# A change to a kernel

A Trainium2 kernel in raw Bass. Each change is traced through the code before it is run; then its result is given, and at the end why.

## The inputs

The reference program's inputs, by name, type and shape:

~~~text
L0_attn_x: float32 [2, 1024, 128]
L0_attn_ln_w: float32 [128]
L0_attn_ln_b: float32 [128]
L0_attn_qkv_w: float32 [384, 128]
L0_attn_qkv_b: float32 [384]
L0_attn_out_w: float32 [128, 128]
L0_attn_out_b: float32 [128]
L0_ffn_w_gate: float32 [352, 128]
L0_ffn_w_up: float32 [352, 128]
L0_ffn_w_down: float32 [128, 352]
L1_attn_gamma: float32 [1, 1, 128]
L1_attn_beta: float32 [1, 1, 128]
L1_attn_w_qkv: float32 [128, 384]
L1_attn_w_out: float32 [128, 128]
L1_attn_b_out: float32 [128]
L1_ffn_router_w: float32 [160, 128]
L1_ffn_expert_bias: float32 [160]
L1_ffn_w_gate: float32 [160, 64, 128]
L1_ffn_w_down: float32 [160, 128, 64]
L1_ffn_w_gate_shared: float32 [64, 128]
L1_ffn_w_down_shared: float32 [128, 64]
~~~

## The kernel

This version passes the check below. Parts that the changes do not touch are left out, as marked.

~~~python
import concourse.bass as bass
from concourse import mybir
from contextlib import ExitStack
F32 = mybir.dt.float32
F32R = mybir.dt.float32r
F16 = mybir.dt.float16
BF16 = mybir.dt.bfloat16
I32 = mybir.dt.int32
ALU = mybir.AluOpType
ACT = mybir.ActivationFunctionType
AX = mybir.AxisListType
P = 128
# ... lines 13 to 16 left out
):
    B, N, D = x.shape
    T = B * N
# ... lines 20 to 23 left out
    CH = 512
    NC = T // CH
    CB = N // CH
# ... lines 27 to 39 left out
    NE, INTER, _ = e_gate.shape
    NP = NE // 2
    ROUTED_SCALE = 2.5
    HALF = T // 2
    NE2 = NE - P
    EPS = 1e-5
    assert D == P and T % CH == 0 and P < NE <= 2 * P and 2 * INTER == P and HD1 * H1 == P
    es = ExitStack()
    with es:
        def sb(name, shape, dt, stack=es):
            return stack.enter_context(nc.sbuf_tensor(name, shape, dt))
        def sem(name):
            return es.enter_context(nc.semaphore(name))
        PS = es.enter_context(nc.psum_tensor("PS", [P, 8, 512], F32))
        def bank(k):
            return PS[:, k, :]
        ident = sb("ident", [P, P], F32)
        ident16 = sb("ident16", [P, P], F16)
        identr = sb("identr", [P, P], F32R)
        X = sb("X", [P, NT, D], F32)
        XN = sb("XN", [P, NT, D], F32)
        Hn = sb("Hn", [P, NT, D], F32)
        HT = sb("HT", [P, T], F32)
        stats = sb("stats", [P, NT, 6], F32)
        mv = sb("mv", [P, NT, 2], F32)
        ve = sb("ve", [P, 2, NT], F32)
        sd = sb("sd", [P, 2, NT], F32)
        ir = sb("ir", [P, 2, NT], F32)
        nt = sb("nt", [P, 2, NT], F32)
        cols = sb("cols", [P, 4], F32)
        qkvb = sb("qkvb", [P, 3 * D], F32)
        outb = sb("outb", [P, D], F32)
        outb1 = sb("outb1", [P, D], F32)
        ebias = sb("ebias", [P, NE], F32)
        qkvbr = sb("qkvbr", [P, 2, 3 * D], F32R)
        ebiasr = sb("ebiasr", [P, 2, NE], F32R)
        w1 = sb("w1", [P, 3 * D], F32)
        wo1 = sb("wo1", [P, D], F32)
        rt_raw = sb("rt_raw", [80, 2, D], F32)
        shg_raw = sb("shg_raw", [INTER, D], F32)
# ... lines 80 to 86 stand in the diff
        rt = sb("rt", [P, 2, GT * 32], F32, ph0)
        rn = sb("rn", [P, 2, GT * 32], F32, ph0)
        rw = sb("rw", [P, GT * 32], F32, ph0)
        V = sb("V", [P, NBH, NB, HG * HD0], F32, ph0)
        QT = sb("QT", [P, NHG, N], F16, ph0)
        KT = sb("KT", [P, NHG, N], F16, ph0)
        KM = sb("KM", [P, 2, HG, N], F16, ph0)
        VS = sb("VS", [P, 2, NB, HG, 32], F32, ph0)
        rden = sb("rden", [P, 2, GT * HG], F32, ph0)
        guT = sb("guT", [P, 2, I0], F32, ph0)
        qy = sb("qy", [P, GT * I0], F32, ph0)
        qe = sb("qe", [P, GT * I0], F32, ph0)
        qs = sb("qs", [P, 128], F32, ph0)
        qi = sb("qi", [P, 128], F32, ph0)
        K4 = sb("K4", [P, 2, GT, H0, 4, HD0], F16, ph0)
        gu_raw = sb("gu_raw", [FP, 2 * FA, D], F32, ph0)
        dn_raw = sb("dn_raw", [P, I0], F32, ph0)
        Gs = sb("Gs", [P, 2, I0], F32, ph0)
        pre = ExitStack()
        qkvw_raw = sb("qkvw_raw", [P, 3, D], F32, pre)
        outw_raw = sb("outw_raw", [P, D], F32, pre)
        QK0 = sb("QK0", [P, 2, GT * 32, HD0], F32, pre)
        pre.close()
        NE_SLOTS = 8
        E = sb("E", [P, NE_SLOTS, 1024], F32, ph0)
        OS = sb("OS", [P, 2, CH], F32, ph0)
        outT = sb("outT", [P, D], F32, ph0)
        AO = sb("AO", [P, B, NB, NHG, HG * HD0], F32, ph0)
        dnT = sb("dnT", [FP, FA, P], F32, ph0)
        pre = ExitStack()
        QK1 = sb("QK1", [P, 2, GT * 32, HD0], F32, pre)
        HL = sb("HL", [P, 2, GT, 2, H0, 2, HD0], F16, pre)
        Q4 = sb("Q4", [P, 2, GT, H0, 4, HD0], F16, pre)
        pre.close()
        HF = sb("HF", [P, NT, I0], F32, ph0)
        hT = sb("hT", [FP, 2, FA, P], F32, ph0)
        aoT = sb("aoT", [P, 2, P], F32, ph0)
        ph0.close()
        QK = [QK0[:, 0], QK0[:, 1], QK1[:, 0], QK1[:, 1]]
        XQ, XQT = Hn, HT
        SQ = [a[:, 0:GT * 32 * HD0].rearrange("p (h d) -> p h d", d=HD0) for a in (qy, qe)]
        ph1 = ExitStack()
        XT = sb("XT", [P, T], F32, ph1)
        XH = sb("XH", [P, T], F32R, ph1)
        XL = sb("XL", [P, T], F32R, ph1)
        EK = sb("EK", [P, B, N], F32, ph1)
        EKt = sb("EKt", [P, NT, P], F32, ph1)
        Q1 = sb("Q1", [P, T], F32, ph1)
        V1 = sb("V1", [P, NT, P], F32, ph1)
        O1 = sb("O1", [P, T], F32, ph1)
        kmax = sb("kmax", [P, B], F32, ph1)
        ksum = sb("ksum", [P, B], F32, ph1)
        krec = sb("krec", [P, B], F32, ph1)
        hmask = sb("hmask", [P, P], F32, ph1)
        ctxs = sb("ctxs", [P, B, P], F32, ph1)
        pr = sb("pr", [P, 2, 2, NE], F32, ph1)
        top = sb("top", [P, 2, 8], F32, ph1)
        rest = sb("rest", [P, 2, NE], F32, ph1)
        tsum = sb("tsum", [P, 2], F32, ph1)
# ... lines 146 to 152 stand in the diff
        wgL = sb("wgL", [P, 2, P], F32R, ph1)
        wdH = sb("wdH", [P, 2, P], F32R, ph1)
        wdL = sb("wdL", [P, 2, P], F32R, ph1)
        SI = sb("SI", [P, 2, CH], F32, ph1)
        HM = sb("HM", [P, 4, CH], F32, ph1)
        HH = sb("HH", [P, 4, CH], F32R, ph1)
        HLo = sb("HLo", [P, 4, CH], F32R, ph1)
        MT = sb("MT", [P, T], F32, ph1)
        ph1.close()
        names = (
            "ident_dve bh_act bl_dve ld_x0 ld_x1 ld_x2 ld_x3 ld_attn ld_ffn ld_l1 consts "
            "wT_pe wT_act var_dve sd_act r1_dve xn_pool h_dve hT_pe hT_act qkv_pe qkv_act qkv_dve ss_dve rt_act qkn_dve k4_act k4_dve sq_act "
            "qkT_pe qkT_act qkT_dve fw_dve fw_pe fw_act xq_dve xqT_pe xqT_dve gu_pe silu_act hf_dve hq_dve "
            "st0_dma st1_dma vs_pool qk_pe exp_act av_pe oc_dve oT_pe ao_dve km_zero "
            "ffT_pe ffT_act ff_pe x1_dve "
            "w2T_pe w2T_act xT_pe xT_act xH_act xL_dve h1_pe h1_act rt_pe pr_act cp_dve ct_pe ct_act "
            "k_pe km_dve ek_act q_pe q_act v_pe v_act ekT_pe ekT_act cx_pe cx_dve o1_pe o1_act "
            "sh_pe sh_act hmask_pool res_pool cws0 cws1 cwl00 cwl01 cwl10 cwl11 wgl0 wgl1 wdl0 wdl1 wg_pe wgh_act wgl_dve "
            "g_pe d_pe s_act m_dve hi_act lo_dve mt_act fo_pe fo_dve stored"
        ).split()
        S = {n: sem(n) for n in names}
        ld_x = [S[f"ld_x{g}"] for g in range(NG)]
        st_dma = [S["st0_dma"], S["st1_dma"]]
        cw_dram = nc.dram_tensor("combine_weights", [NE, T], F32).ap()
        block = es.enter_context(nc.Block())
        x_t = x.rearrange("b n d -> (b n) d").rearrange("(t p) d -> p t d", p=P)
        out_t = out.rearrange("b n d -> (b n) d").rearrange("(t p) d -> p t d", p=P)
        col = lambda a: a.rearrange("(d o) -> d o", o=1)
        eg_v = e_gate.rearrange("(j e) i h -> j (e i) h", e=2)
        ed_v = e_down.rearrange("(j e) h i -> j h e i", e=2)
        def stage_loads(eng, n, s, ready):
            for c in range(HG):
                r = slice(32 * c, 32 * c + 32)
                eng.dma_start(KM[r, s, c, :], KT[r, n, :]).then_inc(ready, 16)
        def load_gate(eng, j, q):
            eng.dma_start(wg_raw[:, q, :], one(eg_v, j, "o p h -> (o p) h")).then_inc(S[f"wgl{q}"], 16)
        def load_down(eng, j, q):
            eng.dma_start(wd_raw[:, q, :].rearrange("p (e i) -> p e i", e=2),
                          one(ed_v, j, "o h e i -> (o h) e i")).then_inc(S[f"wdl{q}"], 16)
        def logits(r):
            return bank(4 + r % 2)[:, 0:2 * NE].rearrange("p (t e) -> p t e", t=2)
        def load_combine(eng, j, q, half):
            c = slice(HALF * half, HALF * half + HALF)
            for e in range(2):
                row = cw_dram[bass.ds(j * 2 + e, 1), c]
                eng.dma_start(CWB[INTER * e:INTER * e + INTER, q, half, :], row.broadcast_to([INTER, HALF]))\
# ... lines 199 to 202 left out
        STEPS = 2 * NC
# ... lines 204 to 212 left out
        def _(sp):
# ... lines 214 to 228 left out
            sp.dma_start(ebias[:, :], expert_bias.partition_broadcast(P)).then_inc(S["ld_l1"], 16)
# ... lines 230 to 234 left out
            sp.wait_ge(S["km_zero"], 1)
            for n in range(NBH):
                b, s, turn = n // NHG, n % 2, n // 2
                if n % NHG == 0:
                    sp.wait_ge(S["qkT_act"], by_act(NB * (b + 1)))
                    sp.wait_ge(S["qkT_dve"], by_dve(NB * (b + 1)))
                if n >= 2:
                    sp.wait_ge(S["qk_pe"], 2 * UNITS * (turn - 1) + UNITS * (s + 1))
                stage_loads(sp, n % NHG, s, st_dma[s])
            sp.wait_ge(S["x1_dve"], NT)
            for q in range(2):
                load_gate(sp, q, q)
                load_down(sp, q, q)
            for half in range(2):
                c = slice(HALF * half, HALF * half + HALF)
                sp.wait_ge(S["ct_act"], NT // 4 * (half + 1))
                sp.dma_start(cw_dram[0:P, c], CWT[:, 0, c]).then_inc(S[f"cws{half}"], 16)
                sp.dma_start(cw_dram[P:NE, c], CWT[0:NE2, 1, c]).then_inc(S[f"cws{half}"], 16)
            for half in range(2):
                sp.wait_ge(S[f"cws{half}"], 32)
                for q in range(2):
                    load_combine(sp, q, q, half)
            with sp.Fori(0, NP // 2 - 1) as i:
                for q in range(2):
                    j = i * 2 + (2 + q)
                    sp.wait_ge(S["wg_pe"], i * 2 + (1 + q))
                    load_gate(sp, j, q)
                    sp.wait_ge(S["m_dve"], i * STEPS + (NC * q + NC // 2))
                    load_combine(sp, j, q, 0)
                    sp.wait_ge(S["wg_pe"], i * 2 + (2 + q))
                    load_down(sp, j, q)
                    sp.wait_ge(S["m_dve"], i * STEPS + (NC * q + NC))
                    load_combine(sp, j, q, 1)
            for g in range(NG):
                sp.wait_ge(S["fo_dve"], g + 1)
                sp.dma_start(out_t[:, GT * g:GT * g + GT, :], X[:, GT * g:GT * g + GT, :]).then_inc(S["stored"], 16)
            sp.wait_ge(S["stored"], 16 * NG)
        @block.gpsimd
        def _(pool):
            nc.gpsimd.memset(ident[:, :], 0.0)
# ... lines 275 to 280 stand in the diff
            nc.gpsimd.memset(VS[:, :, :, :, HD0:HD0 + 1], 1.0)
            def stage_v(n, s):
                nc.gpsimd.tensor_copy(
                    VS[:, s, :, :, 0:HD0],
                    V[:, bass.ds(n, 1), :, :].rearrange("p o k (c d) -> p (o k) c d", c=HG)).then_inc(S["vs_pool"], 1)
            pool.wait_ge(S["qkv_act"], NB)
            pool.drain()
            for s in range(2):
                stage_v(s, s)
            pool.drain()
            for g in range(NG):
                pool.wait_ge(S["r1_dve"], g // CB + 1)
                for t in range(GT * g, GT * g + GT):
                    last = nc.gpsimd.tensor_scalar(XN[:, t, :], X[:, t, :], mv[:, t, 0:1], ir[:, 0, t:t + 1],
                                                   ALU.subtract, ALU.mult)
                last.then_inc(S["xn_pool"], 1)
            pool.wait_ge(S["qkv_act"], NT - GT)
            pool.wait_ge(S["qkv_dve"], GT)
            with pool.Fori(0, NBH // 2 - 1) as i:
                for s in range(2):
                    pool.wait_ge(S["av_pe"], i * (2 * KSTEPS) + (KSTEPS * (s + 1) + 4))
# ... lines 302 to 307 stand in the diff
                last = nc.gpsimd.memset(hmask[r, r], 1.0)
            last.then_inc(S["hmask_pool"], 1)
            pool.drain()
            pool.wait_ge(S["ld_l1"], 16 * 9)
            pool.wait_ge(S["h_dve"], 2 * NG)
            nc.gpsimd.tensor_tensor(X[:, :, :], X[:, :, :], XN[:, :, :], ALU.add)
            pool.drain()
            nc.gpsimd.tensor_tensor(X[:, :, :], X[:, :, :], outb1[:, :].unsqueeze(1).broadcast_to([P, NT, D]),
                                    ALU.add).then_inc(S["res_pool"], 1)
        @block.scalar
        def _(act):
            def copy(dst, src):
                return nc.scalar.activation(dst, src, ACT.Copy)
            def roots(n, tiles):
                act.wait_ge(S["var_dve"], n)
                gs = slice(tiles[0], tiles[-1] + 1)
                nc.scalar.activation(sd[:, :, gs], ve[:, :, gs], ACT.Sqrt).then_inc(S["sd_act"], 1)
            def h_T(g):
                act.wait_ge(S["hT_pe"], g + 1)
                nc.scalar.activation(HT[:, CH * g:CH * g + CH], bank(2 + g % 2), ACT.Identity,
                                     bias=cols[:, 1:2], scale=cols[:, 0:1]).then_inc(S["hT_act"], 1)
            def heads(g):
                for j in range(GT):
                    t = GT * g + j
                    act.wait_ge(S["qkv_pe"], t + 1)
                    src = bank(4 + t % 2)
                    qk = src[:, 0:2 * D].rearrange("p (h d) -> p h d", d=HD0)
                    copy(QK[g][:, 32 * j:32 * j + 32, :], qk)
                    nc.scalar.activation(SQ[g % 2][:, 32 * j:32 * j + 32, :], qk, ACT.Square)
                    copy(V[:, NHG * (t // NB):NHG * (t // NB) + NHG, t % NB, :], src[:, 2 * D:3 * D].rearrange("p (n w) -> p n w", n=NHG))\
                        .then_inc(S["qkv_act"], 1)
            def squares(g):
                act.wait_ge(S["qkv_dve"], GT)
                nc.scalar.activation(SQ[g % 2], QK[g][:, :, :], ACT.Square).then_inc(S["sq_act"], 1)
            roots(1, range(NB))
            act.wait_ge(S["wT_pe"], 1)
            copy(qkvT[:, :], bank(0)[:, 0:3 * D]).then_inc(S["wT_act"], 1)
            act.wait_ge(S["wT_pe"], 2)
            copy(outT[:, :], bank(1)[:, 0:D]).then_inc(S["wT_act"], 1)
            act.wait_ge(S["ld_attn"], 96)
            copy(qkvbr[:, 0, :], qkvb[:, :]).then_inc(S["bh_act"], 1)
# ... lines 349 to 358 left out
            def q_rows(g):
                act.wait_ge(S["qkn_dve"], g + 1)
                for j in range(GT):
                    src = HL[:, g % 2, j, 0, :, :, :].rearrange("p h s d -> p h (s d)")
                    last = copy(Q4[:, g % 2, j, :, :, :].rearrange("p h (u s) d -> p h u (s d)", u=2),
                                src.unsqueeze(2).broadcast_to([P, H0, 2, 2 * HD0]))
                return last
            def k_rows(g):
                for j in range(GT):
                    for part in range(2):
                        src = HL[:, g % 2, j, 1, :, part, :].unsqueeze(2).broadcast_to([P, H0, 2, HD0])
                        last = copy(K4[:, g % 2, j, :, 2 * part:2 * part + 2, :], src)
                return last
            def head_T(g):
                for t in range(GT * g, GT * g + GT, 1 if g == 0 else 2):
                    k = t % NB
                    act.wait_ge(S["qkT_pe"], t + 1)
                    src = bank(6 + t % 2).bitcast(F16).rearrange("p (w n t) -> p w n t", w=2, n=NHG)
                    copy(KT[:, :, P * k:P * k + P], src[:, 1, :, :])
                    copy(QT[:, :, P * k:P * k + P], src[:, 0, :, :]).then_inc(S["qkT_act"], 1)
            def exponentials(b):
                with act.Fori(PAIRS * b, PAIRS * b + PAIRS) as i:
                    for u in range(2 * UNITS):
                        if u % 2 == 0:
                            act.wait_ge(S["av_pe"], i * (2 * KSTEPS) + (u // 2 + 1))
                        act.wait_ge(S["qk_pe"], i * (2 * UNITS) + (u + 1))
                        nc.scalar.activation(E[:, u % NE_SLOTS, :], PS[:, 2 * (u % 2):2 * (u % 2) + 2, :], ACT.Exp,
                                             scale=SCALE0).then_inc(S["exp_act"], 1)
            head_roots(0)
            head_roots(1)
            heads(2)
            q_rows(0)
            k_rows(0).then_inc(S["k4_act"], 1)
            head_T(0)
            q_rows(1).then_inc(S["k4_act"], 1)
            head_T(1)
            squares(3)
            for g in (2, 3):
                head_roots(g)
            act.sem_inc(S["exp_act"], 2)
            exponentials(0)
            act.wait_ge(S["fw_pe"], 1)
            copy(guT[:, 0, :], bank(0)[:, 0:I0])
            copy(guT[:, 1, :], bank(1)[:, 0:I0]).then_inc(S["fw_act"], 1)
            act.wait_ge(S["fw_pe"], 2)
            copy(dnT[:, :, :], bank(2)[0:FP, :].rearrange("p (a n) -> p a n", a=FA)).then_inc(S["fw_act"], 1)
# ... lines 405 to 411 stand in the diff
                act.wait_ge(S["gu_pe"], t + 1)
                if t >= 2:
                    act.wait_ge(S["hf_dve"], t - 1)
                nc.scalar.activation(Gs[:, t % 2, :], bank(2 * (t % 4))[:, 0:I0], ACT.Silu)\
                  .then_inc(S["silu_act"], 1)
            exponentials(1)
            def x_T(g):
                act.wait_ge(S["xT_pe"], g + 1)
                copy(XT[:, CH * g:CH * g + CH], bank(2))
                copy(XH[:, CH * g:CH * g + CH], bank(2)).then_inc(S["xH_act"], 1)
                act.wait_ge(S["h1_pe"], g + 1)
                nc.scalar.activation(HT[:, CH * g:CH * g + CH], bank(3), ACT.Identity,
                                     bias=cols[:, 3:4], scale=cols[:, 2:3]).then_inc(S["h1_act"], 1)
            def probabilities(r):
                act.wait_ge(S["rt_pe"], r + 1)
                if r >= 2:
                    act.wait_ge(S["cp_dve"], r - 1)
                nc.scalar.activation(pr[:, r % 2, :, :], logits(r), ACT.Sigmoid).then_inc(S["pr_act"], 1)
            act.wait_ge(S["ld_l1"], 16 * 9)
            copy(ebiasr[:, 0, :], ebias[:, :]).then_inc(S["bh_act"], 1)
            act.wait_ge(S["ld_l1"], 16 * 9)
            for t in range(NT):
                act.wait_ge(S["ffT_pe"], t + 1)
                if t >= 2:
                    act.wait_ge(S["ff_pe"], t - 1)
                copy(hT[:, t % 2, :, :], bank(4 + t % 2)[0:FP, :].rearrange("p (a n) -> p a n", a=FA))
                copy(aoT[:, t % 2, :], bank(6 + t % 2)[:, 0:P]).then_inc(S["ffT_act"], 1)
                if t % GT == 1 and t > GT:
                    roots(B + t // GT, range(t // GT * GT - GT, t // GT * GT))
                if t % GT == 0 and t >= 2 * GT:
                    x_T(t // GT - 2)
            x_T(NG - 2)
            roots(B + NG, range(NT - GT, NT))
            def by_expert(r):
                act.wait_ge(S["ct_pe"], r + 1)
                c = slice(2 * P * r, 2 * P * r + 2 * P)
                copy(CWT[:, 0, c], bank(7)[:, 0:2 * P])
                copy(CWT[0:NE2, 1, c], bank(7)[0:NE2, 2 * P:4 * P]).then_inc(S["ct_act"], 1)
            def q1(c, k):
                act.wait_ge(S["q_pe"], c + 1)
                copy(Q1[:, CH * c:CH * c + CH], bank(k)).then_inc(S["q_act"], 1)
            def v1(g, k):
                act.wait_ge(S["v_pe"], g + 1)
                copy(V1[:, GT * g:GT * g + GT, :], bank(k).rearrange("p (t n) -> p t n", t=GT)).then_inc(S["v_act"], 1)
            def exp_k(b):
                act.wait_ge(S["km_dve"], b + 1)
                nc.scalar.activation(EK[:, b, :], PS[:, 0:CB, :], ACT.Exp,
                                     bias=kmax[:, b:b + 1], accum_out=ksum[:, b:b + 1]).then_inc(S["ek_act"], 1)
            def exp_T(g, k):
                act.wait_ge(S["ekT_pe"], g + 1)
                copy(EKt[:, GT * g:GT * g + GT, :], bank(k).rearrange("p (t n) -> p t n", t=GT))\
                    .then_inc(S["ekT_act"], 1)
            def o1(c, k):
                act.wait_ge(S["o1_pe"], c + 1)
# ... lines 466 to 476 stand in the diff
            by_expert(0)
# ... lines 478 to 488 stand in the diff
                exp_T(g, k)
            by_expert(3)
            probabilities(5)
            exp_T(3, 6)
            by_expert(4)
            probabilities(6)
            by_expert(5)
            probabilities(7)
            o1(0, 0)
            o1(1, 1)
            by_expert(6)
            o1(2, 2)
            o1(3, 6)
            by_expert(7)
            def w_high(n, what, q, at_bank):
                act.wait_ge(S["wg_pe"], n)
                for dst, at in what:
                    last = copy(dst[:, q[at], :], bank(6 + at_bank)[:, P * at:P * at + P])
                last.then_inc(S["wgh_act"], 1)
            def silu(slot, count):
                act.wait_ge(S["g_pe"], count + 1)
                nc.scalar.activation(SI[:, slot % 2, :], bank(4 + slot % 2), ACT.Silu).then_inc(S["s_act"], 1)
# ... lines 511 to 519 stand in the diff
                silu(s, s)
                high(s - 1, s - 1)
            def expert_steps(i, last):
                for s in range(STEPS):
                    if not (last and s + AHEAD - 1 >= STEPS):
                        silu(s + AHEAD - 1, i * STEPS + (s + AHEAD - 1))
                    if not (last and s + AHEAD - 2 >= STEPS):
                        high(s + AHEAD - 2, i * STEPS + (s + AHEAD - 2))
                    q = s // NC
                    if s % NC == 0 and not (last and q == 1):
                        what = ((wdH, 1),) if last else ((wgH, 0), (wdH, 1))
                        w_high(i * 2 + (3 + q), what, (q, 1 - q), q)
            with act.Fori(0, NP // 2 - 1) as i:
                expert_steps(i, False)
            expert_steps(NP // 2 - 1, True)
            for c in range(NC):
                act.wait_ge(S["d_pe"], NC * (NP - 1) + c + 1)
                copy(MT[:, CH * c:CH * c + CH], bank(c)).then_inc(S["mt_act"], 1)
        @block.vector
        def _(dve):
            TT, TS, STT = nc.vector.tensor_tensor, nc.vector.tensor_scalar, nc.vector.scalar_tensor_tensor
            def norm_stats(tiles):
                gs = slice(tiles[0], tiles[-1] + 1)
                for t in tiles:
                    if t % GT == 0:
                        dve.wait_ge(ld_x[t // GT], 16)
                    nc.vector.bn_stats(stats[:, t, :], X[:, t, :])
                dve.drain()
                for t in tiles:
                    nc.vector.bn_aggr(mv[:, t, :], stats[:, t, :])
                dve.drain()
                nc.vector.tensor_scalar_add(ve[:, 0, gs], mv[:, gs, 1], EPS)
                TS(ve[:, 1, gs], mv[:, gs, 1], 1.0 + EPS, EPS * EPS, ALU.mult, ALU.add).then_inc(S["var_dve"], 1)
            def inverse_root(dst, root, square, tmp):
                nc.vector.reciprocal(dst, root)
                dve.drain()
                TT(tmp, dst, dst, ALU.mult)
                dve.drain()
                TT(tmp, tmp, square, ALU.mult)
# ... lines 559 to 561 left out
                TT(dst, dst, tmp, ALU.mult)
# ... lines 563 to 567 left out
            def norm(dst, n, t):
                return TS(dst[:, t, :], X[:, t, :], mv[:, t, 0:1], ir[:, n, t:t + 1], ALU.subtract, ALU.mult)
            def quantise(dst, src, parts, blocks):
# ... lines 571 to 582 left out
                TT(y, src, inv.unsqueeze(2).broadcast_to(wide), ALU.mult)
# ... lines 584 to 593 left out
                return TT(dst, y, s.unsqueeze(2).broadcast_to(wide), ALU.mult)
# ... lines 595 to 599 left out
            for b in range(B):
                norm_stats(range(NB * b, NB * b + NB))
                if b == 0:
                    dve.wait_ge(S["bh_act"], 1)
                    TT(qkvbr[:, 1, :], qkvb[:, :], qkvbr[:, 0, :].bitcast(F32), ALU.subtract).then_inc(S["bl_dve"], 1)
# ... lines 605 to 629 left out
            def split_heads(g):
# ... lines 631 to 633 left out
                TT(qk, qk, rn[:, g % 2, :].unsqueeze(2).broadcast_to([P, GT * 32, HD0]), ALU.mult)
# ... lines 635 to 638 left out
                TT(hl[:, :, 1, :], qk, hl[:, :, 0, :], ALU.subtract).then_inc(S["qkn_dve"], 1)
# ... lines 640 to 658 left out
            def divide(i, gi):
# ... lines 660 to 668 left out
                TT(dst, src[:, :, :, 0:HD0], rd.unsqueeze(3).broadcast_to([P, GT, HG, HD0]),
# ... lines 670 to 697 left out
            def residual():
                dve.drain()
                TT(X[:, :, :], X[:, :, :], XN[:, :, :], ALU.add)
                dve.drain()
                TT(X[:, :, :], X[:, :, :], outb[:, :].unsqueeze(1).broadcast_to([P, NT, D]), ALU.add)
            def second_heads(g):
                split_heads(g)
                q_rows(g)
                k_rows(g)
            square_sums(0)
            square_sums(1)
            split_heads(0)
            split_heads(1)
            k_rows(1)
            heads(3)
            square_sums(2)
            head_T(1)
            square_sums(3)
            second_heads(2)
            output(0)
            second_heads(3)
            output(1)
            quantise_weights()
            output(2)
            for g in range(NG):
                quantise_x(g)
                output(3 + g)
            for m in range(3 + NG, 2 * CB * PAIRS):
                output(m)
            def x_T(g):
                dve.wait_ge(S["xqT_pe"], g + 1)
                nc.vector.tensor_copy(XQT[:, CH * g:CH * g + CH], bank(1 + 2 * (g % 2))).then_inc(S["xqT_dve"], 1)
            x_T(0)
            head_T(2)
            x_T(1)
            x_T(2)
            head_T(3)
            x_T(3)
            for t in range(NT):
                dve.wait_ge(S["silu_act"], t + 1)
                TT(HF[:, t, :], Gs[:, t % 2, :], bank(2 * (t % 4) + 1)[:, 0:I0], ALU.mult).then_inc(S["hf_dve"], 1)
            for g in range(NG):
                quantise_hidden(g)
                output(2 * CB * PAIRS + g)
            residual()
            for m in range(2 * CB * PAIRS + NG, 4 * CB * PAIRS):
                output(m)
            def x1(t):
                dve.wait_ge(S["ff_pe"], t + 1)
                TT(X[:, t, :], X[:, t, :], bank(t % 2)[:, 0:D], ALU.add).then_inc(S["x1_dve"], 1)
            def norms(tiles):
                for t in tiles:
                    norm(XN, 0, t)
                    last = norm(Hn, 1, t)
                if t % GT == GT - 1:
                    last.then_inc(S["h_dve"], 1)
            def x_low(g):
                dve.wait_ge(S["xH_act"], g + 1)
                c = slice(CH * g, CH * g + CH)
                TT(XL[:, c], bank(2), XH[:, c].bitcast(F32), ALU.subtract).then_inc(S["xL_dve"], 1)
            def choose(r):
                prs, w = pr[:, r % 2, :, :], cw[:, r % 2, :, :]
                dve.wait_ge(S["pr_act"], r + 1)
                for t in range(2):
                    nc.vector.max(top[:, t, :], prs[:, t, :])
                dve.drain()
                for t in range(2):
                    nc.vector.match_replace(rest[:, t, :], top[:, t, :], prs[:, t, :], 0.0)
                nc.vector.reduce_sum(tsum[:, :], top[:, :, :], AX.X)
                dve.drain()
                if r >= 2:
                    dve.wait_ge(S["ct_pe"], r - 1)
                TT(w, prs, rest[:, :, :], ALU.subtract)
                nc.vector.tensor_scalar_add(tsum[:, :], tsum[:, :], 1e-9)
                dve.drain()
                nc.vector.reciprocal(tsum[:, :], tsum[:, :])
                dve.drain()
                for t in range(2):
                    last = TS(w[:, t, :], w[:, t, :], tsum[:, t:t + 1], ROUTED_SCALE, ALU.mult, ALU.mult)
                last.then_inc(S["cp_dve"], 1)
            dve.wait_ge(S["xqT_pe"], NG)
            for t in range(NT):
                x1(t)
                g = t // GT - 1
                if t % GT == GT - 1:
                    dve.drain()
                    norm_stats(range(t - GT + 1, t + 1))
                if g >= 0:
                    if t % GT == 0:
                        norm_roots(B + g + 1, range(GT * g, GT * g + GT))
                    elif t % GT == 1:
                        norms((GT * g, GT * g + 1))
                    elif t % GT == 2:
                        norms((GT * g + 2, GT * g + 3))
                    if t % GT == 0 and g >= 1:
                        x_low(g - 1)
            x_low(NG - 2)
            dve.wait_ge(S["bh_act"], 2)
            TT(ebiasr[:, 1, :], ebias[:, :], ebiasr[:, 0, :].bitcast(F32), ALU.subtract).then_inc(S["bl_dve"], 1)
            def k_max(b):
                dve.wait_ge(S["k_pe"], CB * (b + 1))
                nc.vector.tensor_reduce(kmax[:, b:b + 1], PS[:, 0:CB, :], AX.XY, ALU.max, negate=True)\
                    .then_inc(S["km_dve"], 1)
            def context(b):
                dve.wait_ge(S["cx_pe"], b + 1)
                STT(ctxs[:, b, :], bank(2 + b)[:, 0:P], krec[:, b:b + 1], hmask[:, :], ALU.mult, ALU.mult)\
                    .then_inc(S["cx_dve"], 1)
            norm_roots(B + NG, range(NT - GT, NT))
            norms(range(NT - GT, NT))
            k_max(0)
            choose(0)
            x_low(NG - 1)
            k_max(1)
            for r in range(1, 6):
                choose(r)
            dve.wait_ge(S["ek_act"], B)
            nc.vector.reciprocal(krec[:, :], ksum[:, :])
            dve.drain()
            nc.vector.tensor_scalar_mul(krec[:, :], krec[:, :], SCALE1)
            dve.drain()
            dve.wait_ge(S["hmask_pool"], 1)
            context(0)
            choose(6)
            context(1)
            choose(7)
            def w_low(n, what, q, at_bank):
                dve.wait_ge(S["wgh_act"], n)
                for dst, hi, at in what:
                    last = TT(dst[:, q[at], :], bank(6 + at_bank)[:, P * at:P * at + P], hi[:, q[at], :].bitcast(F32),
                              ALU.subtract)
                last.then_inc(S["wgl_dve"], 1)
            def weigh(slot, count, loaded):
                q, half, c = slot // NC % 2, slot // 2 % 2, slot % 2
                dve.wait_ge(S["s_act"], count + 1)
                if c == 0:
                    dve.wait_ge(S[f"cwl{q}{half}"], loaded)
                TT(HM[:, slot % 4, :], SI[:, slot % 2, :], CWB[:, q, half, CH * c:CH * c + CH], ALU.mult)\
                    .then_inc(S["m_dve"], 1)
            def low(slot, count):
                dve.wait_ge(S["hi_act"], count + 1)
                TT(HLo[:, slot % 4, :], HM[:, slot % 4, :], HH[:, slot % 4, :].bitcast(F32), ALU.subtract)\
# ... lines 839 to 845 left out
            def expert_steps(i, last):
                for s in range(STEPS):
# ... lines 848 to 852 left out
                    q = s // NC
                    if s % NC == 0 and not (last and q == 1):
# ... lines 855 to 860 left out
            for g in range(NG):
                dve.wait_ge(S["fo_pe"], g + 1)
                xs = X[:, GT * g:GT * g + GT, :]
                TT(xs, xs, bank(4 + g).rearrange("p (t n) -> p t n", t=GT), ALU.add).then_inc(S["fo_dve"], 1)
        @block.tensor
        def _(pe):
# ... lines 867 to 912 left out
            def scores(i, u):
# ... lines 914 to 917 left out
                q = QT[:, bass.ds(i % PAIRS * 2 + s, 1), CH * c:CH * c + CH].rearrange("p o n -> p (o n)")
# ... lines 919 to 959 left out
            pe.wait_ge(S["bl_dve"], 1)
# ... lines 961 to 990 left out
            TR(bank(0)[:, NE:NE + INTER], shg_raw[:, :], ident[0:INTER, 0:INTER])
            TR(bank(0)[0:INTER, 256:256 + P], shd_raw[:, :], ident[:, :]).then_inc(S["w2T_pe"], 1)
# ... lines 993 to 1006 left out
            pe.wait_ge(S["w2T_act"], 1)
# ... lines 1008 to 1037 left out
            def x_T(g):
# ... lines 1039 to 1041 left out
                if g == NG - 1:
                    pe.wait_ge(S["q_act"], 1)
# ... lines 1044 to 1048 left out
                if g == NG - 1:
                    pe.wait_ge(S["q_act"], 2)
# ... lines 1051 to 1053 left out
            def route(r):
# ... lines 1055 to 1057 left out
                for t in range(2):
# ... lines 1059 to 1061 left out
                    for part in range(2):
                        last = MM(o, identr[:, :], ebiasr[:, part, :], start=False, stop=(part == 1))
# ... lines 1064 to 1079 left out
                last.then_inc(S["ct_pe"], 1)
            def k_T(b):
                for c in range(CB):
                    n = CB * b + c
                    MM(bank(c), w1[:, D:2 * D], HT[:, CH * n:CH * n + CH], start=True, stop=True)\
                        .then_inc(S["k_pe"], 1)
            def q_T(c, k):
                MM(bank(k), w1[:, 0:D], HT[:, CH * c:CH * c + CH], start=True, stop=True).then_inc(S["q_pe"], 1)
            def v_tiles(g, k):
                for j in range(GT):
                    t = GT * g + j
                    last = MM(bank(k)[:, P * j:P * j + P], HT[:, P * t:P * t + P], w1[:, 2 * D:3 * D],
                              start=True, stop=True)
                last.then_inc(S["v_pe"], 1)
            def exp_T(g, k):
                for j in range(GT):
                    n = GT * (g % CB) + j
                    last = TR(bank(k)[:, P * j:P * j + P], EK[:, g // CB, P * n:P * n + P], ident[:, :])
                last.then_inc(S["ekT_pe"], 1)
            def context(b):
                for k in range(NB):
                    t = NB * b + k
                    last = MM(bank(2 + b)[:, 0:P], EKt[:, t, :], V1[:, t, :], start=(k == 0), stop=(k == NB - 1))
                last.then_inc(S["cx_pe"], 1)
            def o_T(c, k):
                MM(bank(k), ctxs[:, c // CB, :], Q1[:, CH * c:CH * c + CH], start=True, stop=True)\
                    .then_inc(S["o1_pe"], 1)
            pe.wait_ge(S["ffT_act"], NT)
            def shared_gate(c):
                if c >= 2:
                    pe.wait_ge(S["sh_act"], c - 1)
                MM(bank(4 + c % 2)[0:INTER, :], shgT[:, :], XT[:, CH * c:CH * c + CH],
                   start=True, stop=True).then_inc(S["sh_pe"], 1)
            pe.wait_ge(S["bl_dve"], 2)
            route(0)
            route(1)
            pe.wait_ge(S["x1_dve"], NT)
            pe.wait_ge(S["h1_act"], NG - 1)
            k_T(0)
# ... lines 1119 to 1150 stand in the diff
            pe.wait_ge(S["ekT_act"], 1)
            exp_T(3, 6)
            pe.wait_ge(S["ekT_act"], 2)
            context(0)
            route(6)
            combine_T(4)
            pe.wait_ge(S["ekT_act"], NG)
            context(1)
            route(7)
            combine_T(5)
            pe.wait_ge(S["cx_dve"], 1)
            o_T(0, 0)
            o_T(1, 1)
            combine_T(6)
            pe.wait_ge(S["cx_dve"], B)
            o_T(2, 2)
            o_T(3, 6)
            combine_T(7)
            pe.wait_ge(S["pr_act"], NT // 2)
            shared_gate(0)
            shared_gate(1)
            for c in range(NC):
                pe.wait_ge(S["o1_act"], c + 1)
                MM(bank(c), wo1[:, :], O1[:, CH * c:CH * c + CH], start=True, stop=False, skip_group_check=True)
            def weights_T(gate_q, down_q, loads, at_bank):
                gate_n, down_n = loads
                last = None
                o = bank(6 + at_bank)
                if gate_q is not None:
                    pe.wait_ge(S[f"wgl{gate_q}"], gate_n)
                    last = TR(o[:, 0:P], wg_raw[:, gate_q, :], ident[:, :])
                if down_q is not None:
                    pe.wait_ge(S[f"wdl{down_q}"], down_n)
# ... lines 1184 to 1189 stand in the diff
                   skip_group_check=True).then_inc(S["sh_pe"], 1)
                if c + 2 < NC:
                    shared_gate(c + 2)
            def gate(slot, count, q):
                if count is not None:
                    pe.wait_ge(S["s_act"], count)
                c = slice(CH * (slot % NC), CH * (slot % NC) + CH)
                o = bank(4 + slot % 2)
                MM(o, wgH[:, q, :], XH[:, c], start=True, stop=False)
                MM(o, wgH[:, q, :], XL[:, c], start=False, stop=False)
                MM(o, wgL[:, q, :], XH[:, c], start=False, stop=True).then_inc(S["g_pe"], 1)
            def down(slot, count, q, stop):
                pe.wait_ge(S["lo_dve"], count + 1)
                o, s = bank(slot % NC), slot % 4
                MM(o, wdH[:, q, :], HH[:, s, :], start=False, stop=False, skip_group_check=True)
                MM(o, wdH[:, q, :], HLo[:, s, :], start=False, stop=False, skip_group_check=True)
                MM(o, wdL[:, q, :], HH[:, s, :], start=False, stop=stop, skip_group_check=True)\
                    .then_inc(S["d_pe"], 1)
            pe.wait_ge(S["ct_act"], NT // 2)
            weights_T(1, None, (16, None), 1)
            pe.wait_ge(S["wgl_dve"], 1)
            pe.wait_ge(S["sh_act"], NC)
            for s in range(AHEAD):
                gate(s, s - 1 if s >= 2 else None, 0)
            def expert_steps(i, last):
                for s in range(STEPS):
                    q, c = s // NC, s % NC
                    if c == 0:
                        pe.wait_ge(S["wgl_dve"], i * 2 + (2 + q))
                    down(s, i * STEPS + s, q, last and q == 1)
                    if c == 0 and not (last and q == 1):
                        weights_T(None if last else q, 1 - q, (i * 16 + 32, i * 16 + 16 * (1 + q)), q)
                    if not (last and s + AHEAD >= STEPS):
                        gate(s + AHEAD, i * STEPS + (s + AHEAD - 1), (s + AHEAD) // NC % 2)
            with pe.Fori(0, NP // 2 - 1) as i:
                expert_steps(i, False)
            expert_steps(NP // 2 - 1, True)
            for g in range(NG):
# ... lines 1228 to 1255 left out
~~~

## The check

Each version is built for the chip and then run in the instruction-level simulator with its race detector on. The run must end, and the outputs must be finite and agree with the reference within bounds. A version can fail by a data race, a semaphore race, a deadlock, NaN or inf, wrong values, a read of memory that it has not written, or a refusal by the build. The simulator fills memory that was never written with NaN and refuses most reads of bytes that still belong to an earlier tile.

## Change 1, to the kernel above

~~~diff
--- before.py
+++ after.py
@@ -80,7 +80,7 @@
         shd_raw = sb("shd_raw", [P, INTER], F32)
         rT = sb("rT", [P, NE], F32)
         shgT = sb("shgT", [P, INTER], F32)
-        shdT = sb("shdT", [INTER, P], F32)
+        shdT = sb("shdT", [P, P], F32)
         ph0 = ExitStack()
         qkvT = sb("qkvT", [P, 3 * D], F32, ph0)
         ss = sb("ss", [P, 2, GT * 32], F32, ph0)
@@ -146,7 +146,7 @@
         cw = sb("cw", [P, 2, 2, NE], F32, ph1)
         CWT = sb("CWT", [P, 2, T], F32, ph1)
         CWB = sb("CWB", [P, 2, 2, HALF], F32, ph1)
-        SHS = sb("SHS", [INTER, 2, CH], F32, ph1)
+        SHS = sb("SHS", [P, 2, CH], F32, ph1)
         wg_raw = sb("wg_raw", [P, 2, P], F32, ph1)
         wd_raw = sb("wd_raw", [P, 2, P], F32, ph1)
         wgH = sb("wgH", [P, 2, P], F32R, ph1)
@@ -275,6 +275,7 @@
             pool.drain()
             nc.gpsimd.affine_select(out=ident[:, :], in_=ident[:, :], compare_op=ALU.not_equal, fill=1.0,
                                     base=0, pattern=[[-1, P]], channel_multiplier=1).then_inc(S["consts"], 1)
+            nc.gpsimd.memset(shdT[INTER:P, :], 0.0)
             nc.gpsimd.memset(KM[:, :, :, :], 0.0).then_inc(S["km_zero"], 1)
             nc.gpsimd.memset(VS[:, :, :, :, :], 0.0)
             pool.drain()
@@ -302,6 +303,7 @@
                     stage_v(i * 2 + (2 + s), s)
             pool.wait_ge(S["x1_dve"], NT)
             nc.gpsimd.memset(hmask[:, :], 0.0)
+            nc.gpsimd.memset(SHS[INTER:P, :, :], 0.0)
             pool.drain()
             for h in range(H1):
                 r = slice(HD1 * h, HD1 * h + HD1)
@@ -405,7 +407,7 @@
             act.wait_ge(S["w2T_pe"], 1)
             copy(rT[:, :], bank(0)[:, 0:NE])
             copy(shgT[:, :], bank(0)[:, NE:NE + INTER])
-            copy(shdT[:, :], bank(0)[0:INTER, 256:256 + P]).then_inc(S["w2T_act"], 1)
+            copy(shdT[0:INTER, :], bank(0)[0:INTER, 256:256 + P]).then_inc(S["w2T_act"], 1)
             for g in (2, 3):
                 head_T(g)
             for t in range(NT):
@@ -466,11 +468,13 @@
                 copy(O1[:, CH * c:CH * c + CH], bank(k)).then_inc(S["o1_act"], 1)
             def shared(c):
                 act.wait_ge(S["sh_pe"], max(2 * c, 1))
-                nc.scalar.activation(SHS[:, c % 2, :], bank(4 + c % 2)[0:INTER, :], ACT.Silu).then_inc(S["sh_act"], 1)
+                nc.scalar.activation(SHS[0:INTER, c % 2, :], bank(4 + c % 2)[0:INTER, :], ACT.Silu).then_inc(S["sh_act"], 1)
             probabilities(0)
             probabilities(1)
             q1(0, 2)
             q1(1, 3)
+            v1(0, 6)
+            v1(1, 7)
             exp_k(0)
             x_T(NG - 1)
             exp_k(1)
@@ -478,11 +482,10 @@
             q1(2, 6)
             q1(3, 2)
             probabilities(2)
-            v1(0, 3)
+            v1(2, 3)
             by_expert(1)
             probabilities(3)
-            for g, k in ((1, 6), (2, 2), (3, 3)):
-                v1(g, k)
+            v1(3, 2)
             by_expert(2)
             probabilities(4)
             for g, k in ((0, 6), (1, 2), (2, 3)):
@@ -511,9 +514,11 @@
             def high(slot, count):
                 act.wait_ge(S["m_dve"], count + 1)
                 copy(HH[:, slot % 4, :], HM[:, slot % 4, :]).then_inc(S["hi_act"], 1)
+            shared(0)
+            shared(1)
             w_high(1, ((wgH, 0), (wdH, 1)), (0, 0), 0)
-            for c in range(NC):
-                shared(c)
+            shared(2)
+            shared(3)
             w_high(2, ((wgH, 0),), (1, 1), 1)
             silu(0, 0)
             for s in range(1, AHEAD - 1):
@@ -1119,32 +1124,29 @@
             pe.wait_ge(S["xL_dve"], NG - 1)
             q_T(0, 2)
             q_T(1, 3)
+            v_tiles(0, 6)
+            v_tiles(1, 7)
             x_T(NG - 1)
             route(2)
             pe.wait_ge(S["ek_act"], 1)
             pe.wait_ge(S["h1_act"], NG)
             k_T(1)
+            pe.wait_ge(S["v_act"], 2)
             combine_T(0)
             q_T(2, 6)
             pe.wait_ge(S["xL_dve"], NG)
             q_T(3, 2)
-            v_tiles(0, 3)
+            v_tiles(2, 3)
             route(3)
             combine_T(1)
-            pe.wait_ge(S["q_act"], 3)
-            v_tiles(1, 6)
             pe.wait_ge(S["q_act"], 4)
-            v_tiles(2, 2)
-            pe.wait_ge(S["v_act"], 1)
-            v_tiles(3, 3)
+            v_tiles(3, 2)
             route(4)
             combine_T(2)
             pe.wait_ge(S["ek_act"], B)
-            pe.wait_ge(S["v_act"], 2)
             exp_T(0, 6)
-            pe.wait_ge(S["v_act"], 3)
+            pe.wait_ge(S["v_act"], 4)
             exp_T(1, 2)
-            pe.wait_ge(S["v_act"], 4)
             exp_T(2, 3)
             route(5)
             combine_T(3)
@@ -1184,6 +1186,7 @@
                     last = TR(o[:, P:2 * P], wd_raw[:, down_q, :], ident[:, :])
                 last.then_inc(S["wg_pe"], 1)
             weights_T(0, 0, (16, 16), 0)
+            pe.wait_ge(S["hmask_pool"], 1)
             for c in range(NC):
                 pe.wait_ge(S["sh_act"], c + 1)
                 MM(bank(c), shdT[:, :], SHS[:, c % 2, :], start=False, stop=False,
~~~

### Trace

1. The hunks, in order.
- `shdT` grows from [INTER, P] to [P, P]; INTER = 64, since `2 * INTER == P`.
- `SHS` grows from [64, 2, CH] to [128, 2, CH], in `ph1`.
- Pool: new `memset(shdT[INTER:P, :], 0.0)` before the `km_zero` memset.
- Pool: new `memset(SHS[INTER:P, :, :], 0.0)` after `wait_ge(S["x1_dve"], NT)`, before the drain.
- ACT copy now writes `shdT[0:INTER, :]`.
- `shared` writes `SHS[0:INTER, ...]`; `v1(0, 6)`, `v1(1, 7)` move ahead of `exp_k(0)`.
- ACT: `v1(2, 3)`, `v1(3, 2)` replace the old v1 calls.
- ACT: `shared(0)`, `shared(1)` move before `w_high(1, ...)`; `shared(2)`, `shared(3)` follow it.
- PE: `v_tiles(0, 6)`, `v_tiles(1, 7)` move before `x_T(NG - 1)`; new wait `v_act` 2; `v_tiles(2, 3)`, `v_tiles(3, 2)`; waits `q_act` 3 and `v_act` 1, 2, 3 go, `v_act` 4 moves up.
- PE: new `wait_ge(S["hmask_pool"], 1)` before the `shdT` matmuls.

2. Sizes. `ld_x0..3` and four `shared` calls give NG = NC = 4, T = 2048, NT = 16, GT = 4, B = 2, CB = 2. Bytes per partition are unchanged (512 for `shdT`, 4096 for `SHS`), as a narrower tensor reserves its bytes on all partitions. The matmul now has K = 128, M = 128, N = 512 fp32: one bank. The memsets target SBUF from partition 64, legal for GpSimd.

3. Is `shdT` fully written before the PE reads it? Rows 0:64 come from ACT under `w2T_act`, awaited by the PE. Rows 64:128 come from the Pool memset, followed by `pool.drain()` and much later `then_inc(S["hmask_pool"], 1)`, which the PE now awaits. `shdT` lives in the outer stack and aliases nothing. Its Pool neighbours write `ident` and `KM`, other bytes. The product gains only 0 × 0 terms.

4. Does the `SHS` memset land on live `ph0` bytes? `SHS` starts after XT, XH, XL, EK, EKt, Q1, V1, O1 (64 KiB), about 7.9 KiB of small tensors, CWT (16 KiB) and CWB (16 KiB): near 104 KiB into the shared region, somewhere in E, OS, AO, dnT or HF. The exact owner depends on sizes left out. The memset waits `x1_dve` 16, so `ff_pe` 16 has fired, and the ff matmuls consume hT and aoT, which ACT copied from the `ffT_pe` transposes. The DVE reaches `x1` only after all `output(m)` calls, which follow the attention. The PE users of dnT, HF and AO stand in lines left out; the printed chain places the memset after tile 15's ff result. The memset is followed by `pool.drain()` and the `hmask_pool` increment, which closes the read side. ACT writes rows 0:64 only, disjoint.

5. `v_tiles(0, 6)` and `v_tiles(1, 7)`: who last read banks 6 and 7? `copy(aoT..., bank(6 + t % 2))` with `ffT_act`, closed by `pe.wait_ge(S["ffT_act"], NT)`. HT tiles 0 to 7 come from `h1_act` 1 and 2; the PE holds `h1_act` ≥ 3. Do the matmuls of PE `x_T(g)` use 6 or 7? Its body is left out; ACT reads banks 2 and 3 for it. V1 is now written earlier and aliases `ph0` bytes; `v1(0, 6)` waits `v_pe` 1, which follows the PE's `x1_dve` 16 wait.

6. Deadlock at the front? ACT: q1(0), q1(1), v1(0) needs `v_pe` 1, v1(1) needs `v_pe` 2; both PE groups precede the `q_act` 1 and 2 waits in `x_T(3)`. exp_k(0) needs `km_dve` 1, from `k_T(0)`. PE `v_act` 2 is met before ACT's `exp_k(0)`. Every wait has its producer earlier in the joint order.

7. Banks 7 and 6 reused. `combine_T(0)` writes bank 7 (read by `by_expert`), `q_T(2, 6)` writes bank 6; both follow `wait_ge(S["v_act"], 2)`, so v1(0) and v1(1) have finished reading.

8. `q_T(3, 2)` follows `xL_dve` 4, whose `x_low(3)` waited `xH_act` 4: bank 2 is free. `v_tiles(2, 3)` writes bank 3, last read by ACT's `h1_act` 4 activation, awaited by `wait_ge(S["h1_act"], NG)`. Tiles 8 to 11 of HT are covered by the same wait.

9. `v_tiles(3, 2)` writes bank 2 after `q_act` 4, the copy q1(3, 2). Tiles 12 to 15 need `h1_act` 4, held. `v_pe` counts 1, 2, 3, 4 for g = 0 to 3; ACT waits g + 1 with banks 6, 7, 3, 2, matching the PE. On ACT, v1(2, 3) needs `v_pe` 3, issued before `route(3)`; v1(3, 2) needs `v_pe` 4, behind `q_act` 4, which ACT raised earlier. No cycle forms through `by_expert(1)`, `probabilities(3)` or `by_expert(2)`.

10. Removed waits. `exp_T(0, 6)` overwrites bank 6, last read by q1(2, 6), increment `q_act` 3. The wait on 3 is gone, but `wait_ge(S["q_act"], 4)` precedes it, and with only four increments 4 includes the third. `exp_T(1, 2)` and `exp_T(2, 3)` follow `v_act` 4, covering v1(2, 3) and v1(3, 2). `context(0)` reads V1 tiles 0 to 7 and `context(1)` tiles 8 to 15, both after `v_act` 4.

11. The `shared` reorder. `sh_pe` sequence: gate0 = 1, gate1 = 2, down0 = 3, gate2 = 4, down1 = 5, gate3 = 6, down2 = 7, down3 = 8. ACT waits 1, 2, 4, 6. shared(0), shared(1) need only the gates, issued before the `o1_act` waits; ACT has already done all o1. w_high(1) needs `wg_pe` 1 from `weights_T(0, 0, ...)`, before the down loop. shared(2) at 4 overwrites SHS slot 0, read by down0 (3); the Trainium skill, "TensorE: Matmul & The Clock Gate", states that matmuls end in program order, so 4 implies 3 is done. shared(3) at 6 covers down1 likewise. Gate2 rewrites bank 4 after `sh_act` 1.

12. A suspicion from step 11: `weights_T(1, None, ..., 1)` writes bank 7 and the expert `gate` writes banks 4 and 5. The first follows `ct_act` 8, and the gates also `wgl_dve` 1 and `sh_act` 4, untouched. `weights_T(0, ...)` writes bank 6, read by w_high(1) while shared reads banks 4 and 5 on the same engine; the DVE `w_low` waits `wgh_act`. `hmask_pool` needs only `x1_dve` 16 and the Pool loop, so the new wait cannot cycle, and the counter has one increment.

13. Weighing. No printed line leaves a bank, V1, `shdT` or `SHS` access unordered, and no wait cycle appears. The riskiest new access is the Pool memset of `SHS[64:128]` over former `ph0` bytes, closed by `pool.wait_ge(S["x1_dve"], NT)` before it and `hmask_pool` after it; next is bank 6 in `exp_T(0, 6)`, closed by `q_act` 4. The version is expected to pass.

Verdict before the run: it passes the check (chance of passing: 80 in 100).

### Result

The version failed with a data race.

~~~text
RaceCondition: Serialization hazard (Pool instruction with Q7 core 4 writing SBUF partitions 64-79 then Pool instruction with Q7 core 0 writing SBUF partitions 64-79): the earlier instruction is Pool instruction #7 and engine Pool is only synchronized with Pool instructions through #5 when the current instruction issues; two Q7 cores both reading, or both writing, the same 16 SBUF partitions at the same time can corrupt data and hang the Pool engine (seen on trn2 hardware). Make the Pool engine wait for the earlier instruction's completion before it issues the current one.
Earlier instruction:
I-244 :  PL TensorScalarAffineSelect out=[dt.float32@ident_set:[[128, 128], [1, 128]]] in=[R[Pool_val_1065353216_245], dt.float32@ident_set:[[128, 128], [1, 128]]] base=0 pattern=[[-1, 128]] channel_multiplier=1 compare_op=AluOpType.not_equal fill_value=nan  update:S[consts]++1
Current instruction:
I-247 :  PL Memset out=[dt.float32@shdT_set+8192:[[128, 64], [1, 128]]] mode=Const constant=0 
~~~

## Trying a fix

The message pairs the `affine_select` on `ident`, Pool instruction #7, with the added `memset(shdT[INTER:P, :], 0.0)`; Pool is synchronized only through #5. Q7 cores are counted from an operand's start partition: `ident` starts at 0, so core 4 writes 64-79; `shdT` starts at 64, so core 0 writes 64-79. Step 3 dismissed this because the bytes differ, but the hazard is per 16 partitions. The added memset set it off. The full-height `KM` memset behind it would clash again, and `SHS[INTER:P, :, :]` behind the full `hmask` memset is the same slip. A repair needs Pool completion between each pair: drains around the `shdT` memset and one before the `SHS` memset, whose following drain exists. Clearing all rows instead would put rows 0:64 in conflict with ACT's copies.

~~~diff
--- before.py
+++ after.py
@@ -276,5 +276,7 @@
             nc.gpsimd.affine_select(out=ident[:, :], in_=ident[:, :], compare_op=ALU.not_equal, fill=1.0,
                                     base=0, pattern=[[-1, P]], channel_multiplier=1).then_inc(S["consts"], 1)
+            pool.drain()
             nc.gpsimd.memset(shdT[INTER:P, :], 0.0)
+            pool.drain()
             nc.gpsimd.memset(KM[:, :, :, :], 0.0).then_inc(S["km_zero"], 1)
             nc.gpsimd.memset(VS[:, :, :, :, :], 0.0)
@@ -304,4 +306,5 @@
             pool.wait_ge(S["x1_dve"], NT)
             nc.gpsimd.memset(hmask[:, :], 0.0)
+            pool.drain()
             nc.gpsimd.memset(SHS[INTER:P, :, :], 0.0)
             pool.drain()
~~~

Each added memset that starts at partition 64 now has a drain on both sides, so no two Q7 cores can write partitions 64-79, or any later 16, together. The drains add no semaphore counts, waits on other engines or space. What remains is a fault that the first one hid, such as the `SHS` rows over former `ph0` bytes or the reordered banks; steps 5 to 11 find those ordered, so passing is likely. Chance of passing: 84 in 100.

The patched version passed the check.

The run confirms the patch, though not on a chip; it cures the fault. Neither the drain after the `shdT` memset nor the `SHS` drain was tested alone. The drains give up overlap between neighbouring Pool instructions. "Clearing all rows instead would put rows 0:64 in conflict" is false for `SHS`: `hmask_pool` reaches ACT through `cx_dve` and `o1_pe` before `shared(0)`. For `shdT`, `km_zero` likely orders it, through left-out PE waits. "A repair needs Pool completion between each pair" is thus too strong, since a common start partition also keeps each partition on one core. Step 4, not "steps 5 to 11", treats the former `ph0` bytes under `SHS`.

## Why change 1 failed

The deciding rule comes from the message: two Q7 cores must not both read, or both write, the same 16 partitions at once, even in different tensors. The Trainium skill, "GPSIMD Engine Reference", agrees that consecutive Pool instructions are no barrier between cores.

In the original kernel the `KM` memset also follows `affine_select` undrained, but both start at partition 0, so each partition keeps its core.

The message reports corruption and hangs on trn2.

The trace in hindsight. Step 3 stood on the faulty pair and closed it wrongly: "Its Pool neighbours write `ident` and `KM`, other bytes." It never asked which core serves partitions 64-79 in each. Step 2 had already noted the deciding fact, "The memsets target SBUF from partition 64, legal for GpSimd", and stopped at legality.

The printed code shows a `pool.drain()` before the `affine_select` and none between it and the added memset; the patched version adds that one. Step 4 missed the same pattern: it never looked at `memset(hmask[:, :], 0.0)` just ahead of the `SHS` memset.

Step 13's "No printed line leaves a bank, V1, `shdT` or `SHS` access unordered" was therefore false. It ranked the `SHS` memset as riskiest, but for the old `ph0` bytes and not for its start partition, and it left the `shdT` memset out. Steps 7, 9, 10 and 11, on banks and counts, hold on recount.

To carry over. When a change adds or moves a GpSimd compute instruction, compare the start partition and the partitions of its operands with those of the Pool instructions that no drain or completion wait separates from it, whatever tensors they touch. Where both read, or both write, overlapping partitions under different start partitions, they need a drain or completion wait between them, or a common start partition.
